# A change to a kernel

A Trainium2 kernel in Tile. Each change is traced through the code before it is run; then its result is given, and at the end why.

## The inputs

From the reference program:

~~~python
kernel_name = 'mk_flamingo_gated_d2_seqx_r8_d89b05'
~~~

The reference program's inputs, by name, type and shape:

~~~text
x: float32 [16, 64, 256]
ctx_2048: float32 [16, 64, 256]
mask_BxS2_ik0: int32 [16, 64]
g_xattn: float32 [2]
g_ffn: float32 [2]
L0_xattn_Wq: float32 [256, 256]
L0_xattn_bq: float32 [256]
L0_xattn_Wk: float32 [256, 256]
L0_xattn_bk: float32 [256]
L0_xattn_Wv: float32 [256, 256]
L0_xattn_bv: float32 [256]
L0_xattn_Wo: float32 [256, 256]
L0_xattn_bo: float32 [256]
L0_xattn_ln_gamma: float32 [256]
L0_xattn_ln_beta: float32 [256]
L0_xattn_residual_scale: float32 []
L0_ffn_rw1: float32 [256, 128]
L0_ffn_rw2: float32 [128, 8]
L0_ffn_w1: float32 [8, 256, 1024]
L0_ffn_b1: float32 [8, 1024]
L0_ffn_w2: float32 [8, 1024, 256]
L0_ffn_b2: float32 [8, 256]
L1_ffn_gate_weight: float32 [64, 256]
L1_ffn_inv_mapping: int32 [8, 8]
L1_ffn_mask_up_W: float32 [8, 256, 8]
L1_ffn_gate_W: float32 [8, 176, 256]
L1_ffn_gate_qa: float32 [8, 8, 8, 256]
L1_ffn_gate_qb: float32 [8, 8, 176, 8]
L1_ffn_gate_scale: float32 [8, 176]
L1_ffn_up_W: float32 [8, 176, 256]
L1_ffn_up_qa: float32 [8, 8, 8, 256]
L1_ffn_up_qb: float32 [8, 8, 176, 8]
L1_ffn_up_scale: float32 [8, 176]
L1_ffn_down_W: float32 [8, 256, 176]
L1_ffn_down_qa: float32 [8, 8, 8, 176]
L1_ffn_down_qb: float32 [8, 8, 256, 8]
L1_ffn_down_scale: float32 [8, 256]
L1_ffn_sh_gate_W: float32 [352, 256]
L1_ffn_sh_up_W: float32 [352, 256]
L1_ffn_sh_down_W: float32 [256, 352]
~~~

## The kernel

This version passes the check below. Parts that the changes do not touch are left out, as marked.

~~~python
from contextlib import ExitStack
import numpy as np
import concourse.bass as bass
import concourse.tile as tile
from concourse import mybir
from concourse.bass import ts
from concourse.masks import make_identity
from concourse._compat import with_exitstack
F32 = mybir.dt.float32
I32 = mybir.dt.int32
AF = mybir.ActivationFunctionType
ALU = mybir.AluOpType
AX = mybir.AxisListType
PSUM = bass.MemoryType.PSUM
DRAM = bass.MemoryType.DRAM
P = 128
B, S, H = 16, 64, 256
NT = B * S
NJ = NT // P
NB = NT // 512
NH, HD = 16, 16
HP = NH // 2
E0, I0 = 8, 1024
NM = I0 // P
# ... lines 25 to 32 left out
INORDER = {mybir.EngineType.PE, mybir.EngineType.DVE, mybir.EngineType.Activation}
WA_G, WA_U, WA_A, WA_QG, WA_QU, WA_N = 0, 352, 704, 960, 1136, 1312
WD_D, WD_A, WD_N = 0, 512, 640
WS_N = 2 * I1 + H
I2 = I1 - P
IB = 64 + I2
X_G, X_U, X_B, X_A, X_H = 0, 128, 256, 368, 496
X_Q, X_QB, X_N = 992, 1120, 1232
D_1, D_A1, D_2, D_A2, D_N = 0, 256, 320, 576, 640
# ... lines 42 to 47 stand in the diff
        self.short = short
        self.ntl = 20 if short else E0 + 2 * NT // P
        self.nfirst = 14 if short else E0 + NT // P
        self.more = self.ntl - E0
        self.groups = [(0, 2), (2, 4), (4, 6), (6, 8)] if short else [(0, 4), (4, 8)]
        self.tag = "s" if short else "g"
@with_exitstack
def flamingo(ctx: ExitStack, tc: tile.TileContext, a, out):
    nc = tc.nc
    flag = ctx.enter_context(tc.tile_pool(name="flag", bufs=1))
    wrong = flag.tile([P, 1], I32, tag="wrong", name="wrong")
    network(tc, a, out, Plan(True), wrong)
    again = nc.values_load(wrong[0:1, 0:1], min_val=0, max_val=1)
# ... lines 61 to 63 left out
def network(ctx: ExitStack, tc: tile.TileContext, a, out, plan, wrong):
    nc = tc.nc
    v, g, s, pe = nc.vector, nc.gpsimd, nc.scalar, nc.tensor
    const = ctx.enter_context(tc.tile_pool(name="const", bufs=1))
    per = ctx.enter_context(tc.tile_pool(name="per", bufs=1))
    sm = ctx.enter_context(tc.tile_pool(name="sm", bufs=3))
    ps_mm = ctx.enter_context(tc.tile_pool(name="ps_mm", bufs=4, space=PSUM))
    ps_o = ctx.enter_context(tc.tile_pool(name="ps_o", bufs=2, space=PSUM))
    ps_x = ctx.enter_context(tc.tile_pool(name="ps_x", bufs=1, space=PSUM))
    def mm():
        return ps_mm.tile([P, 512], F32, tag="mm", name="mm")
    def po():
        return ps_o.tile([P, 512], F32, tag="po", name="po")
    rt = ctx.enter_context(tc.tile_pool(name="rt", bufs=1))
    dram = ctx.enter_context(tc.tile_pool(name="dram", bufs=1, space=DRAM))
    front = ctx.enter_context(ExitStack())
    x = [per.tile([P, H], F32, tag=f"x{j}", name=f"x{j}") for j in range(NJ)]
    wa = front.enter_context(tc.tile_pool(name="wa", bufs=1))
# ... lines 82 to 105 left out
    ident = const.tile([P, P], F32, tag="ident", name="ident")
# ... lines 107 to 111 left out
    ones = const.tile([P, P], F32, tag="ones", name="ones")
# ... lines 113 to 115 left out
    m8, rev8, iota, umask = cst[:, 0:8], cst[:, 8:16], cst[:, 16:17], cst[:, 17:81]
# ... lines 117 to 122 left out
    tgx0, tgx1, tgf0, tgf1 = (tg[:, i : i + 1] for i in range(4))
    rs = const.tile([P, 1], F32, tag="rs", name="rs")
    v.tensor_scalar(rs, sc[:, 0:1], 0.0, 0.3, ALU.max, ALU.min)
    kept = tc.keep_in_program_order
# ... lines 127 to 142 left out
    def layernorm_parts(dsts, srcs, local=False):
# ... lines 144 to 146 left out
        for i, src in enumerate(srcs):
            st = sm.tile([P, 6], F32, tag="st", name="st")
# ... lines 149 to 158 left out
    def transposed(dst, tiles, keep=False):
        n = len(tiles)
        for c in range(2):
            p = mm()
            for i, t in enumerate(tiles):
                ins = pe.transpose(p[:, ts(i, P)], t[:, ts(c, P)], ident)
# ... lines 165 to 169 left out
    xs = dram.tile([E0 * CAP + P, HX], F32, tag="xs", name="xs")
    ys = dram.tile([2 * NT + plan.ntl * P, H], F32, tag="ys", name="ys")
# ... lines 172 to 176 left out
    low = rt.tile([P, 2 * E0, 2 * E0], F32, tag="low", name="low")
    thr = rt.tile([P, 8], F32, tag="thr", name="thr")
    eidx = rt.tile([P, 2 * E0], F32, tag="eidx", name="eidx")
    erow = rt.tile([P, E0], F32, tag="erow", name="erow")
    til = rt.tile([P, plan.more], F32, tag="til", name="til")
    spare = rt.tile([P, plan.ntl], F32, tag="spare", name="spare")
# ... lines 183 to 196 left out
    masks = rt.tile([P, NJ, 2, E0], F32, tag="masks", name="masks")
# ... lines 198 to 200 left out
    upto = rt.tile([P, len(plan.groups), E0], F32, tag="upto", name="upto")
    puts = []
    mk = rt.tile([P, NJ, 2], F32, tag="mk", name="mk")
    own = rt.tile([P, len(plan.groups), 2, E0], F32, tag="own", name="own")
    bad = rt.tile([P, 1], F32, tag="bad", name="bad")
    srow = rt.tile([P, NJ, 2], I32, tag="srow", name="srow")
    fr = front.enter_context(tc.tile_pool(name="fr", bufs=1))
    xna = fr.tile([P, 2, NJ, HX], F32, tag="xna", name="xna")
    xn0 = [[xna[:, k, j] for j in range(NJ)] for k in range(2)]
    def router(q):
        j0, j1 = plan.groups[q]
        js, nj = slice(j0, j1), j1 - j0
        def t4(n, *shape):
            return fr.tile([P, *(shape or (nj, E0))], F32, tag=f"{n}{nj}", name=n)
        def col(t):
            return t.unsqueeze(2).to_broadcast([P, nj, E0])
# ... lines 217 to 237 left out
        for k in range(2):
# ... lines 239 to 244 left out
            v.tensor_tensor(mask, eq, col(zz), ALU.is_equal)
            if k == 0:
                v.copy_predicated(left, mask.bitcast(I32), low1.unsqueeze(1).to_broadcast([P, nj, E0]))
        m2 = t4("m2")
        v.tensor_tensor(m2, masks[:, js, 0, :], masks[:, js, 1, :], ALU.add)
        v.tensor_reduce(own[:, q], masks[:, js].rearrange("p j k e -> p k e j"), AX.X, ALU.add)
        yield
        pe.matmul(pk, tri, m2, start=True, stop=False)
        if q:
            pe.matmul(pk, ones, upto[:, q - 1].unsqueeze(1).to_broadcast([P, nj, E0]), start=False, stop=False)
        for d in range(1, nj):
            pe.matmul(pk[:, d:nj, :], ones, m2[:, 0 : nj - d, :], start=False, stop=d == nj - 1)
        at = t4("at")
        v.scalar_tensor_tensor(at, pk, float(1 - P), erow.unsqueeze(1).to_broadcast([P, nj, E0]), ALU.add, ALU.add)
        ww = t4("ww", nj, 2, E0)
        v.tensor_tensor(ww, masks[:, js], at.unsqueeze(2).to_broadcast([P, nj, 2, E0]), ALU.mult)
        sf = t4("sf", nj, 2)
        v.tensor_reduce(sf, ww, AX.X, ALU.add)
        v.tensor_copy(srow[:, js], sf)
        v.tensor_tensor(upto[:, q], own[:, q, 0], own[:, q, 1], ALU.add)
        if q:
            v.tensor_tensor(upto[:, q], upto[:, q], upto[:, q - 1], ALU.add)
        def send(j, k):
            put = g.indirect_dma_start(
                out=xs,
                out_offset=bass.IndirectOffsetOnAxis(ap=srow[:, j, k : k + 1], axis=0),
                in_=xn0[k][j],
                in_offset=None,
            )
            if plan.short:
                kept(put)
            tc.declare_no_dep(put.ins, group="put" + plan.tag, reason="rows of their own")
            tc.add_to_no_dep_group("put" + plan.tag, put.ins)
        for j in range(j0, j1):
            for k in range(2):
                puts.append((send, j, k))
        yield
    def router_weights():
        d, z = fr.tile([P, NJ, E0], F32, tag="rd", name="rd"), fr.tile([P, NJ, 2], F32, tag="rz", name="rz")
        v.tensor_tensor(d, lg, top[:, :, 0].unsqueeze(2).to_broadcast([P, NJ, E0]), ALU.subtract)
        v.tensor_tensor(z, top, top[:, :, 0].unsqueeze(2).to_broadcast([P, NJ, 2]), ALU.subtract)
        s.activation(d, d, AF.Exp)
        s.activation(z, z, AF.Exp)
        zz = fr.tile([P, NJ], F32, tag="rzz", name="rzz")
# ... lines 289 to 294 stand in the diff
        rows = wa.tile([P, 3, H], F32, tag="rows", name="rows")
        for i in range(3):
            nc.sync.dma_start(rows[:, i, :], a["rows"][i : i + 1, :].to_broadcast([P, H]))
        mi = wa.tile([P, B], I32, tag="mi", name="mi")
        nc.sync.dma_start(mi, a["maskT"])
        mf = wa.tile([P, B], F32, tag="mf", name="mf")
        v.tensor_copy(mf, mi)
        att = wa.tile([P, B], F32, tag="att", name="att")
        v.tensor_scalar(att, mf, 0.5, None, ALU.is_gt)
        nb = wa.tile([P, B], F32, tag="nb", name="nb")
        v.tensor_scalar(nb, att, -1.0, 50.0, ALU.add, ALU.mult)
        zero = wa.tile([P, 4 * HX], F32, tag="zero", name="zero")
        g.memset(zero, 0.0)
        fills = [(xs[r : r + 4 * P], 4 * HX) for r in range(0, E0 * CAP, 4 * P)] + [(xs[E0 * CAP :], HX)]
        if plan.short:
            fills += [(ys[r : r + 4 * P], 4 * H) for r in range(0, 2 * NT, 4 * P)]
        def zeros(n=None):
            for d, w in fills[:n]:
                kept(nc.sync.dma_start(d.rearrange("(p i) d -> p (i d)", p=P), zero[:, :w]))
            del fills[:n]
        def general():
            def clean(dst, src, n):
                fin = tmp.tile([P, 512], F32, tag="fin", name="fin")[:, :n]
                lo = tmp.tile([P, 512], F32, tag="lo", name="lo")[:, :n]
                hi = tmp.tile([P, 512], F32, tag="hi", name="hi")[:, :n]
                v.tensor_scalar(fin, src, 0.0, 0.0, ALU.mult, ALU.is_equal)
                v.tensor_scalar(lo, src, 0.0, -LIM, ALU.min, ALU.max)
                v.tensor_scalar(hi, src, 0.0, LIM, ALU.max, ALU.min)
                v.tensor_tensor(dst, lo, hi, ALU.add)
                v.copy_predicated(dst, fin.bitcast(I32), src)
            zeros()
            router_constants()
            for q in range(NB):
                js = range(4 * q, 4 * q + 4)
                tok = ts(q, 512)
                atT = wk.tile([P, 2, 512], F32, tag="atT", name="atT")
                for c in range(2):
                    clean(atT[:, c, :], ctxT[:, c, tok], 512)
                kT = wk.tile([P, 2, 512], F32, tag="kT", name="kT")
                for i in range(2):
                    p = mm()
                    for k in range(2):
                        pe.matmul(p, wts["WkT"][:, k, ts(i, P)], atT[:, k, :], start=k == 0, stop=k == 1)
                    raw = tmp.tile([P, 512], F32, tag="raw", name="raw")
# ... lines 339 to 369 left out
                hts = []
                xns = [tmp.tile([P, H], F32, tag="xn", name="xn", bufs=4) for j in js]
                layernorm(xns, [x[j] for j in js])
                for xn in xns:
                    ht = wk.tile([P, H], F32, tag="ht", name="ht", bufs=4)
# ... lines 375 to 386 left out
                def scores(jj):
# ... lines 388 to 396 left out
                    for b2 in range(2):
# ... lines 398 to 409 left out
                        lo = tmp.tile([P, 512], F32, tag="slo", name="slo")
# ... lines 411 to 413 left out
                        ex = tmp.tile([P, HP, S], F32, tag="ex", name="ex", bufs=4)
# ... lines 415 to 473 left out
        def short():
# ... lines 475 to 548 left out
                exs[j] = ex = tmp.tile([P, 2, 512], F32, tag="ex", name="ex", bufs=3)
# ... lines 550 to 562 left out
            def attend(j):
                ex = exs.pop(j).rearrange("p b (h q) -> p b h q", q=S)
# ... lines 565 to 578 left out
                v.tensor_tensor(
                    cx.rearrange("p (h d) -> p h d", d=HD),
                    pav[:, :, 0:HD],
                    z.unsqueeze(2).to_broadcast([P, NH, HD]),
                    ALU.mult,
                )
            def turned(j):
                cts[j] = cxT = tmp.tile([P, 2, P], F32, tag="cxT", name="cxT")
                p = mm()
                cx = cxs.pop(j)
                for c in range(2):
                    pe.transpose(p[:, ts(c, P)], cx[:, ts(c, P)], ident)
                s.copy(cxT.rearrange("p c t -> p (c t)"), p[:, :H])
            def result(j):
                cxT = cts.pop(j)
                pd = po()[:, :H]
                pe.matmul(pd, ones[0:1, :], rows[0:1, 0, :], start=True, stop=False)
                for k in range(2):
                    pe.matmul(pd, cxT[:, k, :], wts["WoT"][:, k, :], start=False, stop=k == 1)
                st6 = sm.tile([P, 6], F32, tag="st", name="st")
# ... lines 599 to 603 left out
                d2 = tmp.tile([P, H], F32, tag="d2", name="d2")
                v.scalar_tensor_tensor(d2, pd, dmv[:, j, 0:1], tgg, ALU.subtract, ALU.mult)
                v.scalar_tensor_tensor(x[j], d2, r, x[j], ALU.mult, ALU.add)
            for q in range(NB):
                Vs[q] = V = wk.tile([P, 8, HP, 2, 17], F32, tag="V", name="V")
# ... lines 609 to 615 left out
            queries_of(0)
            cleared(0)
            spread(0)
            cleared(1)
            normed_of(1)
            keys_of(1)
            values_of(1)
            queries_of(1)
# ... lines 624 to 644 stand in the diff
                        scores(j)
                    if j == NJ:
                        spreads.close()
                    if j > 1:
                        turned(j - 2)
                    if 0 < j <= NJ:
                        attend(j - 1)
                    go(before.get(j, ()))
# ... lines 653 to 659 stand in the diff
            v.tensor_scalar(okd, dmv[:, :, 1], 1.0e30, None, ALU.is_lt)
            v.tensor_tensor(okk, okk, okd, ALU.add)
            v.tensor_reduce(bad, okk, AX.X, ALU.add)
            v.tensor_scalar(bad, bad, -1.0, 16.0, ALU.mult, ALU.add)
        if plan.short:
# ... lines 665 to 675 stand in the diff
        vs[q] = t = ck.tile([P, 8, HP, 34], F32, tag="V", name="V", bufs=1)
        nc.sync.dma_start(t, a["v1"][:, ts(q, 8)])
    kb = ck.tile([P, 2, 8, 2 * P], F32, tag="kb", name="kb", bufs=1)
    def cleared_keys(c):
        g.memset(kb[:, c], 0.0)
    def keys(j):
        for h in range(8):
            r = ts(h, HD)
            nc.sync.dma_start(
                kb[r, :, h, :],
                a["ctxT"].rearrange("(c p) t -> p c t", p=P)[r, :, j * P : (j + 2) * P],
            )
    yks = {}
    def outputs(q):
        for k in range(2):
            yks[q, k] = yk = ct.tile([P, 4, H], F32, tag=f"yk{k}", name=f"yk{k}", bufs=1)
            r = NT * k + 512 * q
            nc.sync.dma_start(yk, ys[r : r + 512, :].rearrange("(j p) d -> p j d", p=P))
    def normed(j, n=1):
        t = [ct.tile([P, H], F32, tag="xn", name="xn", bufs=5) for i in range(n)]
        xns.update(enumerate(t, j))
        return layernorm_parts(t, x[j : j + n])
    def attention_inputs(q):
        work = []
        for j in range(4 * q, 4 * q + 4):
            for k in range(2):
                ins = v.scalar_tensor_tensor(x[j], yks[q, k][:, j % 4, :], mg[:, j, k : k + 1], x[j], ALU.mult, ALU.add)
                if j > 3 and k == 0:
                    kept(ins)
            work.append(normed(j))
            next(work[-1])
            if len(work) > 1:
                next(work[-2], None)
        next(work[-1], None)
    def turned(j, dst):
        p = mm()
        xn = xns.pop(j)
        for c in range(2):
            pe.transpose(p[:, ts(c, P)], xn[:, ts(c, P)], ident)
        s.copy(dst, p[:, :H].rearrange("p (c t) -> p c t", c=2))
# ... lines 716 to 736 left out
        exs[j] = ex = ct.tile([P, NH, S], F32, tag="ex", name="ex", bufs=3)
# ... lines 738 to 809 left out
    def gate(q):
        def big(n, w=E1):
            return gr.tile([P, 4, w], F32, tag=n, name=n)
        def col(t, w, k):
            return t.unsqueeze(2).to_broadcast([P, w, k])
# ... lines 815 to 831 left out
        v.tensor_tensor(wdn, pe64, rest[:, :, 0:E1], ALU.subtract)
        yield
        p = mm()
        for i in range(4):
            pe.transpose(p[:E1, ts(i, P)], wdn[:, i, :], ident)
        wT = gr.tile([E1, 512], F32, tag="wT", name="wT", bufs=1)
        s.copy(wT, p[:E1, :])
        yield
        pf = po()
# ... lines 841 to 845 left out
        fk = fl.rearrange("p j (f k) -> p (j f) k", k=K1)
        sl = gr.tile([P, 4 * F1], F32, tag=f"scl{q}", name=f"scl{q}")
        v.tensor_reduce(sl, fk, AX.X, ALU.add)
# ... lines 849 to 851 left out
        v.tensor_scalar(so, fl, 0.0, -1.0e9, ALU.is_equal, ALU.mult)
        v.tensor_tensor(so, so, fl, ALU.add)
        z = sm.tile([P, 4 * F1], F32, tag="z32", name="z32")
        v.tensor_reduce(z, sk, AX.X, ALU.max)
        v.tensor_tensor(sk, sk, col(z, 4 * F1, K1), ALU.subtract)
        s.activation(so, so, AF.Exp)
        yield
        v.tensor_reduce(z, sk, AX.X, ALU.add)
        v.reciprocal(z, z)
        v.tensor_tensor(sk, sk, col(z, 4 * F1, K1), ALU.mult)
        yield
        p = mm()
        for i in range(4):
            pe.transpose(p[:E1, ts(i, P)], so[:, i, :], ident)
        t = gr.tile([P, 512], F32, tag=f"sT{q}", name=f"sT{q}")
        for i in range(2):
            s.copy(t[E1 * i : E1 * i + E1], p[:E1, :])
# ... lines 869 to 1070 stand in the diff
            attention_inputs(0)
            turn(t - 1)
            fetch(t + 2)
            queries(0)
            queries(1)
            u = up(t + 1)
            next(u)
            scores(0)
            next(u)
            d = down(t)
            next(d)
            weighted(0)
            scores(1)
            keys(2)
            both(d)
            fetch(t + 3)
            queries(2)
            folded(0, 0)
            u = up(t + 2)
            next(u)
# ... lines 1091 to 1094 left out
            next(u)
            attend(0, 1)
            queries(3)
            d = down(t + 1)
            next(d)
# ... lines 1100 to 1102 left out
            both(d)
            attend(1, 0)
            folded(1, 1)
            u = up(t + 3)
            next(u)
# ... lines 1108 to 1110 left out
            next(u)
            attend(2, 0)
            folded(2, 1)
            d = down(t + 2)
            next(d)
            attend(2, 1)
            folded(3, 0)
            both(d)
            attend(3, 0)
            folded(3, 1)
            for j in range(3):
                gate_inputs(j)
            attend(3, 1)
            d = down(t + 3)
            next(d)
            for j in range(3):
                logits(j)
# ... lines 1128 to 1133 stand in the diff
        hp = st.enter_context(tc.tile_pool(name="gh", bufs=5, side="right", reuse_waits="tile"))
        steps = [(q, f) for q in range(NB) for f in range(F1)]
        acc = [wk.tile([P, H], F32, tag=f"acc{j}", name=f"acc{j}") for j in range(NJ)]
        wxs = [wk.tile([P, X_N], F32, tag=f"wx{i}", name=f"wx{i}") for i in range(3)]
        for t in wxs:
            for o in (X_B, X_H + X_B, X_QB):
                g.memset(t[:, o + I2 : o + 64], 0.0)
        packs = {}
        def weights(n):
            q, f = steps[n]
            wx = wxs[n % 3]
            src = a["wx"][f]
            dst = wx[:, : 2 * X_H].rearrange("p (k c) -> p k c", k=2)
            for at, o, ob in ((WA_G, X_G, X_B), (WA_U, X_U, X_B + 64)):
                t = src[:, at : at + 2 * I1].rearrange("p (k i) -> p k i", k=2)
                nc.sync.dma_start(dst[:, :, o : o + P], t[:, :, :P])
                nc.sync.dma_start(dst[:, :, ob : ob + I2], t[:, :, P:])
            nc.sync.dma_start(dst[:, :, X_A:], src[:, WA_A:WA_QG].rearrange("p (k i) -> p k i", k=2))
            for h, at, ob in ((slice(0, KR), WA_QG, X_QB), (slice(KR, P), WA_QU, X_QB + 64)):
                nc.sync.dma_start(wx[h, X_Q:X_QB], src[h, at : at + P])
                nc.sync.dma_start(wx[:, ob : ob + I2], src[:, at + P : at + I1])
            wd = wp.tile([P, D_N], F32, tag="wd", name="wd", bufs=5)
            src = a["wd"][f]
            for o, at, w in ((0, WD_D, H), (D_A1, WD_A, KR)):
                nc.sync.dma_start(wd[:IC, o : o + w], src[:, at : at + w])
                nc.sync.dma_start(wd[IC:, o : o + w], src[: P - IC, at + w : at + 2 * w])
                nc.sync.dma_start(wd[64:IB, D_2 + o : D_2 + o + w], src[P - IC :, at + w : at + 2 * w])
            nc.sync.dma_start(wd[:KR, D_2:D_A2], a["wb"][f, :, :H])
            wm = wp.tile([P, P], F32, tag="wm", name="wm")
            for c in range(2):
                nc.sync.dma_start(wm[E1 * c : E1 * c + E1], a["wb"][f, :, H + c * P : H + c * P + P])
            ws = wp.tile([P, WS_N], F32, tag="ws", name="ws")
            nc.sync.dma_start(ws, a["ws"][f : f + 1, :].to_broadcast([P, WS_N]))
            for h, o in ((slice(0, KR), 0), (slice(KR, P), I1)):
                g.tensor_tensor(wx[h, X_Q:X_QB], wx[h, X_Q:X_QB], ws[h, o : o + P], ALU.mult)
                ob = X_QB + 64 * (o > 0)
                g.tensor_tensor(wx[:, ob : ob + I2], wx[:, ob : ob + I2], ws[:, o + P : o + I1], ALU.mult)
            g.tensor_tensor(wd[:KR, D_2:D_A2], wd[:KR, D_2:D_A2], ws[:KR, 2 * I1 :], ALU.mult)
            packs[n] = wx, wd, wm
        def shared(q):
            sh = wk.tile([P, 3, 512], F32, tag="sh", name="sh")
            for n, (i0, w) in enumerate(SH):
                pg, pu = mm(), mm()
# ... lines 1177 to 1201 left out
        def inputs(n):
# ... lines 1203 to 1206 left out
            for c in range(2):
                h = slice(E1 * c, E1 * c + E1)
                ins = pe.matmul(p[:, c, :], wm[h, :], sT[q][h, :], start=True, stop=True)
# ... lines 1210 to 1212 left out
        def up(n):
            wx, wd, wm = packs[n]
            wr, xe = wrs[n], xes.pop(n)
            def part(p, o, w):
                for k in range(2):
                    pe.matmul(p[:w], wx[:, k * X_H + o : k * X_H + o + w], xe[:, k, :], start=k == 0, stop=False)
            pa = mm()
            for k in range(2):
                o = k * X_H + X_A
                pe.matmul(pa, wx[:, o : o + P], xe[:, k, :], start=k == 0, stop=k == 1)
            aw = hp.tile([P, 512], F32, tag="aw", name="aw", bufs=2)
            v.tensor_tensor(aw, pa, wr, ALU.mult)
            pg, pu, pb = mm(), mm(), mm()
            part(pg, X_G, P)
            part(pu, X_U, P)
            part(pb, X_B, IB)
            for p, h in ((pg, slice(0, KR)), (pu, slice(KR, P))):
                kept(pe.matmul(p, wx[h, X_Q:X_QB], aw[h, :], start=False, stop=True))
            if n + 1 < len(steps) and steps[n + 1][0] == steps[n][0]:
                inputs(n + 1)
            kept(pe.matmul(pb[:IB], wx[:, X_QB:], aw, start=False, stop=True))
            h1s[n] = h1 = hp.tile([P, 512], F32, tag="h1", name="h1")
            d2s[n] = d2 = hp.tile([P, 512], F32, tag="d2", name="d2")
            s.activation(h1, pg, AF.Silu)
            v.tensor_tensor(h1, pu, h1, ALU.mult)
            s.activation(d2[64:IB], pb[:I2], AF.Silu)
            v.tensor_tensor(d2[64:IB], pb[64:IB], d2[64:IB], ALU.mult)
        def low(ns):
# ... lines 1241 to 1250 left out
        def down(n):
            q, f = steps[n]
            wd = packs.pop(n)[1]
            h1, d2 = h1s.pop(n), d2s.pop(n)
            for i in range(4):
                j = 4 * q + i
                p = po()
                pe.matmul(p[:, :H], h1[:, ts(i, P)], wd[:, D_1:D_A1], start=True, stop=False)
                pe.matmul(p[:, :H], d2[:IB, ts(i, P)], wd[:IB, D_2:D_A2], start=False, stop=True)
                o = i * F1 + f
                v.scalar_tensor_tensor(acc[j], p[:, :H], scl[q][:, o : o + 1], acc[j], ALU.mult, ALU.add)
                if f == F1 - 1:
                    v.scalar_tensor_tensor(x[j], acc[j], tgf1, x[j], ALU.mult, ALU.add)
                    store(j, x[j])
# ... lines 1265 to 1275 left out
        between = {
# ... lines 1277 to 1289 left out
        with tc.manual_schedule(engines=INORDER):
# ... lines 1291 to 1334 left out
def _arrays(i):
    perm = np.array([(2 * hp + q) * HD + d for q in range(2) for hp in range(HP) for d in range(HD)])
    tok = np.ascontiguousarray
    ctx = i["ctx_2048"]
# ... lines 1339 to 1414 left out
~~~

## The check

Each version is built for the chip and then run in the instruction-level simulator with its race detector on. The run must end, and the outputs must be finite and agree with the reference within bounds. A version can fail by a data race, a semaphore race, a deadlock, NaN or inf, wrong values, a read of memory that it has not written, or a refusal by the build. The simulator fills memory that was never written with NaN and refuses most reads of bytes that still belong to an earlier tile. Tile gives a tile its slot at its first write; tiles of one tag take their slots in the order in which the code first writes them, while other ready work may be reordered; a deadlock over slots is found when the kernel is built.

## Change 1, to the kernel above

~~~diff
--- before.py
+++ after.py
@@ -42,6 +42,7 @@
 CAP = NT + P
 FW = 4
 XG = 10
+EARLY = 3
 HX = H + 1
 class Plan:
     def __init__(self, short):
@@ -289,6 +290,35 @@
         v.tensor_reduce(zz, d, AX.X, ALU.add)
         v.reciprocal(zz, zz)
         v.tensor_tensor(mk, z, zz.unsqueeze(2).to_broadcast([P, NJ, 2]), ALU.mult)
+    tiles, later = {}, []
+    mg = rt.tile([P, NJ, 2], F32, tag="mg", name="mg")
+    if plan.short:
+        perm = rt.tile([P, E0], I32, tag="perm", name="perm")
+        prow = rt.tile([P, E0], I32, tag="prow", name="prow")
+        eix = rt.tile([P, EARLY], I32, tag="eix", name="eix")
+        turn8 = rt.tile([E0, E0], F32, tag="turn8", name="turn8")
+        full = rt.tile([P, 1], F32, tag="full", name="full")
+    def ranked():
+        def t8(n, *shape):
+            return fr.tile([P, *shape, E0], F32, tag=n, name=n)
+        p = po()[:, :E0]
+        pe.matmul(p, ones, upto[:, 1], start=True, stop=True)
+        key, enough, rank, which = t8("key"), t8("enough"), t8("rank"), t8("which")
+        over = t8("over", E0)
+        v.scalar_tensor_tensor(key, p, float(E0), rev8, ALU.mult, ALU.add)
+        e3 = [P, E0, E0]
+        v.tensor_tensor(over, key.unsqueeze(1).to_broadcast(e3), key.unsqueeze(2).to_broadcast(e3), ALU.is_gt)
+        v.tensor_reduce(rank, over, AX.X, ALU.add)
+        i8 = eidx[:, :E0]
+        v.tensor_tensor(over, rank.unsqueeze(1).to_broadcast(e3), i8.unsqueeze(2).to_broadcast(e3), ALU.is_equal)
+        v.tensor_tensor(over, over, i8.unsqueeze(1).to_broadcast(e3), ALU.mult)
+        v.tensor_reduce(which, over, AX.X, ALU.add)
+        v.tensor_scalar(eix, which[:, :EARLY], float(CAP), iota, ALU.mult, ALU.add)
+        v.tensor_copy(perm, which)
+        v.tensor_scalar(prow, which, float(CAP), None, ALU.mult)
+        v.tensor_scalar(turn8, rank[:E0, :], iota[:E0, :], None, ALU.is_equal)
+        v.tensor_scalar(enough, key, 8.0 * (P - 1), None, ALU.is_ge)
+        v.tensor_reduce(full, enough, AX.X, ALU.add)
     with ExitStack() as st:
         wk = st.enter_context(tc.tile_pool(name="wk", bufs=2))
         tmp = st.enter_context(tc.tile_pool(name="tmp", bufs=2))
@@ -624,21 +654,32 @@
             spread(1)
             zeros()
             r = [router(i) for i in range(len(plan.groups))]
+            def early():
+                for t in range(EARLY):
+                    tiles[t] = xg = rt.tile([P, HX], F32, tag=f"xg{t}", name=f"xg{t}")
+                    kept(
+                        g.indirect_dma_start(
+                            out=xg,
+                            out_offset=None,
+                            in_=xs,
+                            in_offset=bass.IndirectOffsetOnAxis(ap=eix[:, t : t + 1], axis=0),
+                        )
+                    )
             def send(n):
                 for put, *jk in puts[:n]:
                     put(*jk)
                 del puts[:n]
-            before = {5: [0], 6: [0], 7: [0, (2,), 1], 8: [1]}
-            behind = {
-                3: [0], 5: [0, 1], 7: [1, (1,), 2, (1,)],
-                9: [1, (2,), 2, 2, 3, (2,), 2, 2, (4,), 3, 3, 3, 3, (4,)],
-            }
+            before = {5: [0], 7: [1, (2,)], 8: [1, ranked, (2,)]}
+            behind = {3: [0], 4: [0], 5: [0, 1], 6: [0, 1], 7: [1, 2, (2,)], 8: [2, (2,)], 9: [2, 3, early]}
             def go(pieces):
                 for i in pieces:
                     if isinstance(i, tuple):
                         send(*i)
+                    elif callable(i):
+                        i()
                     else:
                         next(r[i])
+            later.append(go)
             with tc.manual_schedule(engines={mybir.EngineType.PE}):
                 for j in range(NJ + 2):
                     if j < NJ:
@@ -653,7 +694,6 @@
                     if j > 1:
                         result(j - 2)
                     go(behind.get(j, ()))
-            router_weights()
             okk = wa.tile([P, 8], F32, tag="okk", name="okk")
             v.tensor_scalar(okk, kq, 1.0e30, None, ALU.is_lt)
             okd = wa.tile([P, NJ], F32, tag="okd", name="okd")
@@ -665,11 +705,255 @@
             short()
         else:
             general()
+    moe = ctx.enter_context(ExitStack())
+    if moe:
+        st = moe
+        fw = st.enter_context(tc.tile_pool(name="fw", bufs=FW, side="right", reuse_waits="tile"))
+        wk = st.enter_context(tc.tile_pool(name="fk", bufs=1, side="right"))
+        hp = st.enter_context(tc.tile_pool(name="fh", bufs=2, side="right"))
+        tmp = st.enter_context(tc.tile_pool(name="ft", bufs=3, side="right"))
+        def fk(n, *shape, dt=F32):
+            return wk.tile([P, *shape], dt, tag=n, name=n)
+        cnt, act = fk("cnt", 2, 2, E0), fk("act", 2, E0)
+        eti, xrow = fk("eti", plan.more, dt=I32), fk("xrow", plan.more, dt=I32)
+        coef = fk("coef", NJ, 2, E0)
+        def tables():
+            pc = po()[:, : 4 * E0].rearrange("p (h k e) -> p h k e", h=2, e=E0)
+            n = len(plan.groups)
+            for q in range(n // 2):
+                pe.matmul(pc[:, 0], ones, own[:, q], start=q == 0, stop=q == n // 2 - 1)
+            for q in range(n):
+                pe.matmul(pc[:, 1], ones, own[:, q], start=q == 0, stop=q == n - 1)
+            v.tensor_copy(cnt, pc)
+            v.tensor_scalar(act, cnt[:, 1], 0.5, None, ALU.is_gt)
+            n = fk("n", 2, E0)
+            v.tensor_tensor(n, cnt[:, :, 0], cnt[:, :, 1], ALU.add)
+            ge = fk("ge", 2, E0, 8)
+            v.tensor_tensor(
+                ge,
+                n.unsqueeze(3).to_broadcast([P, 2, E0, 8]),
+                thr.unsqueeze(1).unsqueeze(1).to_broadcast([P, 2, E0, 8]),
+                ALU.is_ge,
+            )
+            nt = fk("nt", 2, E0)
+            v.tensor_reduce(nt, ge, AX.X, ALU.add)
+            v.tensor_tensor(nt[:, 1], nt[:, 1], nt[:, 0], ALU.subtract)
+            ntf = nt.rearrange("p h e -> p (h e)")
+            lo = fk("lo", 2 * E0, 2 * E0)
+            v.tensor_tensor(lo, ntf.unsqueeze(1).to_broadcast([P, 2 * E0, 2 * E0]), low, ALU.mult)
+            t0 = fk("t0", 2 * E0)
+            v.tensor_reduce(t0, lo, AX.X, ALU.add)
+            row0 = fk("row0", 2, E0)
+            v.tensor_copy(row0[:, 0], erow)
+            v.scalar_tensor_tensor(row0[:, 1], nt[:, 0], float(P), erow, ALU.mult, ALU.add)
+            row0f = row0.rearrange("p h e -> p (h e)")
+            v.scalar_tensor_tensor(row0f, t0, -float(P), row0f, ALU.mult, ALU.add)
+            te = fk("te", 2 * E0)
+            v.tensor_tensor(te, t0, ntf, ALU.add)
+            if plan.short:
+                ex = fk("ex", 4)
+                v.tensor_scalar(ex[:, 0:1], te[:, 2 * E0 - 1 :], plan.more + 0.5, None, ALU.is_gt)
+                v.tensor_scalar(ex[:, 1:2], te[:, E0 - 1 : E0], plan.nfirst - E0 + 0.5, None, ALU.is_gt)
+                pb = po()
+                pe.matmul(pb[:, 0:1], ones, bad, start=True, stop=True)
+                v.tensor_scalar(ex[:, 2:3], pb[:, 0:1], 0.5, None, ALU.is_gt)
+                v.tensor_scalar(ex[:, 3:4], full, EARLY - 0.5, None, ALU.is_lt)
+                anyof = fk("anyof", 1)
+                v.tensor_reduce(anyof, ex, AX.X, ALU.max)
+                v.tensor_copy(wrong, anyof)
+            all16 = [P, plan.more, 2 * E0]
+            tb = til.unsqueeze(2).to_broadcast(all16)
+            has, done = fk("has", plan.more, 2 * E0), fk("done", plan.more, 2 * E0)
+            v.tensor_tensor(has, tb, t0.unsqueeze(1).to_broadcast(all16), ALU.is_ge)
+            v.tensor_tensor(done, tb, te.unsqueeze(1).to_broadcast(all16), ALU.is_ge)
+            v.tensor_tensor(has, has, done, ALU.subtract)
+            et, rw, got = fk("et", plan.more), fk("rw", plan.more), fk("got", plan.more)
+            v.tensor_reduce(got, has, AX.X, ALU.add)
+            v.tensor_tensor(done, has, eidx.unsqueeze(1).to_broadcast(all16), ALU.mult)
+            v.tensor_reduce(et, done, AX.X, ALU.add)
+            v.tensor_copy(eti, et)
+            v.tensor_tensor(done, has, row0f.unsqueeze(1).to_broadcast(all16), ALU.mult)
+            v.tensor_reduce(rw, done, AX.X, ALU.add)
+            v.tensor_tensor(et, til, got, ALU.mult)
+            v.scalar_tensor_tensor(rw, et, float(P), rw, ALU.mult, ALU.add)
+            v.tensor_scalar(got, got, -float(E0 * CAP), float(E0 * CAP), ALU.mult, ALU.add)
+            v.tensor_tensor(xrow, rw, got, ALU.add)
+            v.tensor_scalar(mg, mk, tgf0, None, ALU.mult)
+            c0, c1 = fk("c0", NJ, E0), fk("c1", NJ, E0)
+            def col(k):
+                return mk[:, :, k].unsqueeze(2).to_broadcast([P, NJ, E0])
+            v.tensor_tensor(c0, masks[:, :, 0, :], col(0), ALU.mult)
+            v.tensor_tensor(c1, masks[:, :, 1, :], col(1), ALU.mult)
+            v.tensor_tensor(coef[:, :, 1, :], c0, c1, ALU.add)
+            for k, t in enumerate((c0, c1)):
+                v.tensor_tensor(
+                    t, act[:, k, :].unsqueeze(1).to_broadcast([P, NJ, E0]), masks[:, :, k, :], ALU.subtract
+                )
+                v.tensor_tensor(t, t, col(k), ALU.mult)
+            v.tensor_tensor(coef[:, :, 0, :], c0, c1, ALU.add)
+            v.tensor_tensor(coef[:, :, 1, :], coef[:, :, 1, :], coef[:, :, 0, :], ALU.add)
+        packs = {}
+        def weights(t):
+            if t < E0 and plan.short:
+                e = bass.ds(nc.sync.value_load(perm[0:1, t : t + 1], min_val=0, max_val=E0 - 1), 1)
+            elif t < E0:
+                e = slice(t, t + 1)
+            else:
+                e = bass.ds(nc.sync.value_load(eti[0:1, t - E0 : t - E0 + 1], min_val=0, max_val=E0 - 1), 1)
+            w1 = fw.tile([P, 2, I0], F32, tag="w1", name="w1")
+            nc.sync.dma_start(w1, a["w1"].rearrange("e (k p) i -> e p k i", p=P)[e])
+            b1 = fw.tile([P, NM], F32, tag="b1", name="b1")
+            nc.sync.dma_start(b1, a["b1T"][:, e, :])
+            w2 = fw.tile([P, NM, H], F32, tag="w2", name="w2")
+            nc.sync.dma_start(w2, a["w2"].rearrange("e (m p) d -> e p m d", p=P)[e])
+            packs[t] = w1, b1, w2
+        def rows(t):
+            xg = tmp.tile([P, HX], F32, tag="xg", name="xg", bufs=XG + 1)
+            if t < E0 and plan.short:
+                r = nc.sync.value_load(prow[0:1, t : t + 1], min_val=0, max_val=(E0 - 1) * CAP)
+                nc.sync.dma_start(xg, xs[bass.ds(r, P), :])
+            elif t < E0:
+                nc.sync.dma_start(xg, xs[CAP * t : CAP * t + P, :])
+            else:
+                r = nc.sync.value_load(xrow[0:1, t - E0 : t - E0 + 1], min_val=0, max_val=E0 * CAP)
+                nc.sync.dma_start(xg, xs[bass.ds(r, P), :])
+            tiles[t] = xg
+        def fetch(t):
+            xg = tiles[t]
+            to = tmp.tile([P, 1], F32, tag="to", name="to", bufs=8)
+            v.tensor_scalar(to, xg[:, H:], 0.0, spare[:, t : t + 1], ALU.is_equal, ALU.mult)
+            yrow = tmp.tile([P, 1], I32, tag="yrow", name="yrow", bufs=8)
+            v.scalar_tensor_tensor(yrow, xg[:, H:], -1.0, to, ALU.add, ALU.add)
+            p = mm()
+            for c in range(2):
+                pe.transpose(p[:, ts(c, P)], xg[:, ts(c, P)], ident)
+            xt = tmp.tile([P, 2, P], F32, tag="xt", name="xt")
+            v.tensor_copy(xt.rearrange("p c t -> p (c t)"), p[:, :H])
+            tiles[t] = xt, yrow
+        hts = {}
+        def up(t):
+            xt, (w1, b1, w2) = tiles[t][0], packs[t]
+            hts[t] = ht = hp.tile([P, NM, P], F32, tag="ht", name="ht")
+            for m4 in range(2):
+                p = mm()
+                for i in range(4):
+                    m = 4 * m4 + i
+                    for k in range(2):
+                        pe.matmul(p[:, ts(i, P)], w1[:, k, ts(m, P)], xt[:, k, :], start=k == 0, stop=k == 1)
+                for i in range(4):
+                    m = 4 * m4 + i
+                    s.activation(ht[:, m, :], p[:, ts(i, P)], AF.Gelu, bias=b1[:, m : m + 1])
+                yield
+        def down(t):
+            ht, w2, (xt, yrow) = hts.pop(t), packs.pop(t)[2], tiles.pop(t)
+            p = po()
+            for m in range(NM):
+                pe.matmul(p[:, :H], ht[:, m, :], w2[:, m, :], start=m == 0, stop=m == NM - 1)
+                if m == NM // 2 - 1:
+                    yield
+            y = tmp.tile([P, H], F32, tag="y", name="y", bufs=5)
+            v.tensor_copy(y, p[:, :H])
+            put = g.indirect_dma_start(
+                out=ys, out_offset=bass.IndirectOffsetOnAxis(ap=yrow, axis=0), in_=y, in_offset=None
+            )
+            tc.declare_no_dep(put.ins, group="ret" + plan.tag, reason="rows of their own")
+            tc.add_to_no_dep_group("ret" + plan.tag, put.ins)
+            if t < E0:
+                nc.sync.dma_start((cry if plan.short else cr)[t : t + 1, :], y[0:1, :])
+            yield
+        def constants(js):
+            for j in js:
+                p = mm()
+                pe.transpose(p[: 2 * E0, :P], coef[:, j].rearrange("p k e -> p (k e)"), ident)
+                cT = tmp.tile([2 * E0, P], F32, tag="cT", name="cT")
+                s.copy(cT, p[: 2 * E0, :P])
+                p = po()
+                pe.matmul(p[:, :H], cT, cr, start=True, stop=True)
+                v.scalar_tensor_tensor(x[j], p[:, :H], tgf0, x[j], ALU.mult, ALU.add)
+        def own_rows():
+            if plan.short:
+                constant_rows()
+                p = mm()
+                pe.matmul(p[:E0, :H], turn8, cry, start=True, stop=True)
+                s.copy(cr[:E0, :], p[:E0, :H])
+        between = {
+            7: [lambda: cleared_keys(0)],
+            8: [lambda: cleared_keys(1)],
+            9: [own_rows, lambda: constants(range(0, 4)), lambda: values(0)],
+            10: [lambda: constants(range(4, 8)), lambda: keys(0)],
+            plan.nfirst - 1: [lambda: outputs(0)],
+        }
+        cr = wk.tile([2 * E0, H], F32, tag="cr", name="cr")
+        b2c = wk.tile([P, 2, 2 * E0], F32, tag="b2c", name="b2c")
+        cry = wk.tile([E0, H], F32, tag="cry", name="cry")
+        def constant_rows():
+            g.memset(b2c, 0.0)
+            for k in range(2):
+                nc.sync.dma_start(b2c[:, k, E0:], a["b2T"][ts(k, P), :])
+            p = mm()
+            for k in range(2):
+                pe.transpose(p[: 2 * E0, ts(k, P)], b2c[:, k, :], ident)
+            s.copy(cr, p[: 2 * E0, :H])
+        def both(work):
+            for _ in work:
+                pass
+        def turn(t):
+            fetch(t + 2)
+            both(up(t + 1))
+            both(down(t))
+            if t + XG < plan.ntl:
+                rows(t + XG)
+            if t + FW < plan.ntl:
+                weights(t + FW)
+            for f in between.get(t, ()):
+                f()
+        if plan.short:
+            go = later[0]
+            for t in range(FW):
+                weights(t)
+            with tc.manual_schedule(engines={mybir.EngineType.PE}):
+                go([2, 2, 3, 3])
+                fetch(0)
+                go([(4,), 3])
+                both(up(0))
+                go([3, (4,)])
+                for t in range(EARLY, E0):
+                    rows(t)
+                fetch(1)
+                fetch(2)
+                both(up(1))
+                both(down(0))
+                weights(FW)
+                both(up(2))
+                router_weights()
+                tables()
+                both(down(1))
+                weights(FW + 1)
+                d = down(2)
+                next(d)
+                fetch(3)
+                both(d)
+                weights(FW + 2)
+                fetch(4)
+                both(up(3))
+            for t in range(E0, XG + EARLY):
+                rows(t)
+            t0 = EARLY
+        else:
+            for t in range(FW):
+                weights(t)
+            constant_rows()
+            tables()
+            for t in range(XG):
+                rows(t)
+            fetch(0)
+            fetch(1)
+            both(up(0))
+            t0 = 0
     front.close()
     ck = ctx.enter_context(tc.tile_pool(name="ck", bufs=2))
     ct = ctx.enter_context(tc.tile_pool(name="ct", bufs=2))
     gr = ctx.enter_context(tc.tile_pool(name="gr", bufs=1))
-    mg = rt.tile([P, NJ, 2], F32, tag="mg", name="mg", bufs=1)
     future = umask.bitcast(I32).unsqueeze(1).to_broadcast([P, NH, S])
     vs, xns, exs = {}, {}, {}
     def values(q):
@@ -869,202 +1153,9 @@
         sT[q] = t
         nc.sync.dma_start(sTd[q], t[:E1])
         yield
-    with ExitStack() as st:
-        fw = st.enter_context(tc.tile_pool(name="fw", bufs=FW, side="right", reuse_waits="tile"))
-        wk = st.enter_context(tc.tile_pool(name="fk", bufs=1, side="right"))
-        hp = st.enter_context(tc.tile_pool(name="fh", bufs=2, side="right"))
-        tmp = st.enter_context(tc.tile_pool(name="ft", bufs=3, side="right"))
-        def fk(n, *shape, dt=F32):
-            return wk.tile([P, *shape], dt, tag=n, name=n)
-        pc = po()[:, : 4 * E0].rearrange("p (h k e) -> p h k e", h=2, e=E0)
-        n = len(plan.groups)
-        for q in range(n // 2):
-            pe.matmul(pc[:, 0], ones, own[:, q], start=q == 0, stop=q == n // 2 - 1)
-        for q in range(n):
-            pe.matmul(pc[:, 1], ones, own[:, q], start=q == 0, stop=q == n - 1)
-        cnt = fk("cnt", 2, 2, E0)
-        v.tensor_copy(cnt, pc)
-        act = fk("act", 2, E0)
-        v.tensor_scalar(act, cnt[:, 1], 0.5, None, ALU.is_gt)
-        n = fk("n", 2, E0)
-        v.tensor_tensor(n, cnt[:, :, 0], cnt[:, :, 1], ALU.add)
-        ge = fk("ge", 2, E0, 8)
-        v.tensor_tensor(
-            ge,
-            n.unsqueeze(3).to_broadcast([P, 2, E0, 8]),
-            thr.unsqueeze(1).unsqueeze(1).to_broadcast([P, 2, E0, 8]),
-            ALU.is_ge,
-        )
-        nt = fk("nt", 2, E0)
-        v.tensor_reduce(nt, ge, AX.X, ALU.add)
-        v.tensor_tensor(nt[:, 1], nt[:, 1], nt[:, 0], ALU.subtract)
-        ntf = nt.rearrange("p h e -> p (h e)")
-        lo = fk("lo", 2 * E0, 2 * E0)
-        v.tensor_tensor(lo, ntf.unsqueeze(1).to_broadcast([P, 2 * E0, 2 * E0]), low, ALU.mult)
-        t0 = fk("t0", 2 * E0)
-        v.tensor_reduce(t0, lo, AX.X, ALU.add)
-        row0 = fk("row0", 2, E0)
-        v.tensor_copy(row0[:, 0], erow)
-        v.scalar_tensor_tensor(row0[:, 1], nt[:, 0], float(P), erow, ALU.mult, ALU.add)
-        row0f = row0.rearrange("p h e -> p (h e)")
-        v.scalar_tensor_tensor(row0f, t0, -float(P), row0f, ALU.mult, ALU.add)
-        te = fk("te", 2 * E0)
-        v.tensor_tensor(te, t0, ntf, ALU.add)
-        if plan.short:
-            ex = fk("ex", 3)
-            v.tensor_scalar(ex[:, 0:1], te[:, 2 * E0 - 1 :], plan.more + 0.5, None, ALU.is_gt)
-            v.tensor_scalar(ex[:, 1:2], te[:, E0 - 1 : E0], plan.nfirst - E0 + 0.5, None, ALU.is_gt)
-            pb = po()
-            pe.matmul(pb[:, 0:1], ones, bad, start=True, stop=True)
-            v.tensor_scalar(ex[:, 2:3], pb[:, 0:1], 0.5, None, ALU.is_gt)
-            anyof = fk("anyof", 1)
-            v.tensor_reduce(anyof, ex, AX.X, ALU.max)
-            v.tensor_copy(wrong, anyof)
-        all16 = [P, plan.more, 2 * E0]
-        tb = til.unsqueeze(2).to_broadcast(all16)
-        has, done = fk("has", plan.more, 2 * E0), fk("done", plan.more, 2 * E0)
-        v.tensor_tensor(has, tb, t0.unsqueeze(1).to_broadcast(all16), ALU.is_ge)
-        v.tensor_tensor(done, tb, te.unsqueeze(1).to_broadcast(all16), ALU.is_ge)
-        v.tensor_tensor(has, has, done, ALU.subtract)
-        et, rw, got = fk("et", plan.more), fk("rw", plan.more), fk("got", plan.more)
-        v.tensor_reduce(got, has, AX.X, ALU.add)
-        v.tensor_tensor(done, has, eidx.unsqueeze(1).to_broadcast(all16), ALU.mult)
-        v.tensor_reduce(et, done, AX.X, ALU.add)
-        eti = fk("eti", plan.more, dt=I32)
-        v.tensor_copy(eti, et)
-        v.tensor_tensor(done, has, row0f.unsqueeze(1).to_broadcast(all16), ALU.mult)
-        v.tensor_reduce(rw, done, AX.X, ALU.add)
-        v.tensor_tensor(et, til, got, ALU.mult)
-        v.scalar_tensor_tensor(rw, et, float(P), rw, ALU.mult, ALU.add)
-        v.tensor_scalar(got, got, -float(E0 * CAP), float(E0 * CAP), ALU.mult, ALU.add)
-        xrow = fk("xrow", plan.more, dt=I32)
-        v.tensor_tensor(xrow, rw, got, ALU.add)
-        v.tensor_scalar(mg, mk, tgf0, None, ALU.mult)
-        coef = fk("coef", NJ, 2, E0)
-        c0, c1 = fk("c0", NJ, E0), fk("c1", NJ, E0)
-        def col(k):
-            return mk[:, :, k].unsqueeze(2).to_broadcast([P, NJ, E0])
-        v.tensor_tensor(c0, masks[:, :, 0, :], col(0), ALU.mult)
-        v.tensor_tensor(c1, masks[:, :, 1, :], col(1), ALU.mult)
-        v.tensor_tensor(coef[:, :, 1, :], c0, c1, ALU.add)
-        for k, t in enumerate((c0, c1)):
-            v.tensor_tensor(
-                t, act[:, k, :].unsqueeze(1).to_broadcast([P, NJ, E0]), masks[:, :, k, :], ALU.subtract
-            )
-            v.tensor_tensor(t, t, col(k), ALU.mult)
-        v.tensor_tensor(coef[:, :, 0, :], c0, c1, ALU.add)
-        v.tensor_tensor(coef[:, :, 1, :], coef[:, :, 1, :], coef[:, :, 0, :], ALU.add)
-        packs, tiles = {}, {}
-        def weights(t):
-            if t < E0:
-                e = slice(t, t + 1)
-            else:
-                e = bass.ds(nc.sync.value_load(eti[0:1, t - E0 : t - E0 + 1], min_val=0, max_val=E0 - 1), 1)
-            w1 = fw.tile([P, 2, I0], F32, tag="w1", name="w1")
-            nc.sync.dma_start(w1, a["w1"].rearrange("e (k p) i -> e p k i", p=P)[e])
-            b1 = fw.tile([P, NM], F32, tag="b1", name="b1")
-            nc.sync.dma_start(b1, a["b1T"][:, e, :])
-            w2 = fw.tile([P, NM, H], F32, tag="w2", name="w2")
-            nc.sync.dma_start(w2, a["w2"].rearrange("e (m p) d -> e p m d", p=P)[e])
-            packs[t] = w1, b1, w2
-        def rows(t):
-            xg = tmp.tile([P, HX], F32, tag="xg", name="xg", bufs=XG + 2)
-            if t < E0:
-                nc.sync.dma_start(xg, xs[CAP * t : CAP * t + P, :])
-            else:
-                r = nc.sync.value_load(xrow[0:1, t - E0 : t - E0 + 1], min_val=0, max_val=E0 * CAP)
-                nc.sync.dma_start(xg, xs[bass.ds(r, P), :])
-            tiles[t] = xg
-        def fetch(t):
-            xg = tiles[t]
-            to = tmp.tile([P, 1], F32, tag="to", name="to", bufs=8)
-            v.tensor_scalar(to, xg[:, H:], 0.0, spare[:, t : t + 1], ALU.is_equal, ALU.mult)
-            yrow = tmp.tile([P, 1], I32, tag="yrow", name="yrow", bufs=8)
-            v.scalar_tensor_tensor(yrow, xg[:, H:], -1.0, to, ALU.add, ALU.add)
-            p = mm()
-            for c in range(2):
-                pe.transpose(p[:, ts(c, P)], xg[:, ts(c, P)], ident)
-            xt = tmp.tile([P, 2, P], F32, tag="xt", name="xt")
-            v.tensor_copy(xt.rearrange("p c t -> p (c t)"), p[:, :H])
-            tiles[t] = xt, yrow
-        hts = {}
-        def up(t):
-            xt, (w1, b1, w2) = tiles[t][0], packs[t]
-            hts[t] = ht = hp.tile([P, NM, P], F32, tag="ht", name="ht")
-            for m4 in range(2):
-                p = mm()
-                for i in range(4):
-                    m = 4 * m4 + i
-                    for k in range(2):
-                        pe.matmul(p[:, ts(i, P)], w1[:, k, ts(m, P)], xt[:, k, :], start=k == 0, stop=k == 1)
-                for i in range(4):
-                    m = 4 * m4 + i
-                    s.activation(ht[:, m, :], p[:, ts(i, P)], AF.Gelu, bias=b1[:, m : m + 1])
-                yield
-        def down(t):
-            ht, w2, (xt, yrow) = hts.pop(t), packs.pop(t)[2], tiles.pop(t)
-            p = po()
-            for m in range(NM):
-                pe.matmul(p[:, :H], ht[:, m, :], w2[:, m, :], start=m == 0, stop=m == NM - 1)
-                if m == NM // 2 - 1:
-                    yield
-            y = tmp.tile([P, H], F32, tag="y", name="y", bufs=5)
-            v.tensor_copy(y, p[:, :H])
-            put = g.indirect_dma_start(
-                out=ys, out_offset=bass.IndirectOffsetOnAxis(ap=yrow, axis=0), in_=y, in_offset=None
-            )
-            tc.declare_no_dep(put.ins, group="ret" + plan.tag, reason="rows of their own")
-            tc.add_to_no_dep_group("ret" + plan.tag, put.ins)
-            if t < E0:
-                nc.sync.dma_start(cr[t : t + 1, :], y[0:1, :])
-            yield
-        def constants(js):
-            for j in js:
-                p = mm()
-                pe.transpose(p[: 2 * E0, :P], coef[:, j].rearrange("p k e -> p (k e)"), ident)
-                cT = tmp.tile([2 * E0, P], F32, tag="cT", name="cT")
-                s.copy(cT, p[: 2 * E0, :P])
-                p = po()
-                pe.matmul(p[:, :H], cT, cr, start=True, stop=True)
-                v.scalar_tensor_tensor(x[j], p[:, :H], tgf0, x[j], ALU.mult, ALU.add)
-        between = {
-            7: [lambda: cleared_keys(0)],
-            8: [lambda: cleared_keys(1)],
-            9: [lambda: constants(range(0, 4)), lambda: values(0)],
-            10: [lambda: constants(range(4, 8)), lambda: keys(0)],
-            plan.nfirst - 1: [lambda: outputs(0)],
-        }
-        for t in range(FW):
-            weights(t)
-        b2c = wk.tile([P, 2, 2 * E0], F32, tag="b2c", name="b2c")
-        g.memset(b2c, 0.0)
-        for k in range(2):
-            nc.sync.dma_start(b2c[:, k, E0:], a["b2T"][ts(k, P), :])
-        cr = wk.tile([2 * E0, H], F32, tag="cr", name="cr")
-        p = mm()
-        for k in range(2):
-            pe.transpose(p[: 2 * E0, ts(k, P)], b2c[:, k, :], ident)
-        s.copy(cr, p[: 2 * E0, :H])
-        for t in range(XG):
-            rows(t)
-        fetch(0)
-        fetch(1)
-        def both(work):
-            for _ in work:
-                pass
-        both(up(0))
-        def turn(t):
-            fetch(t + 2)
-            both(up(t + 1))
-            both(down(t))
-            if t + XG < plan.ntl:
-                rows(t + XG)
-            if t + FW < plan.ntl:
-                weights(t + FW)
-            for f in between.get(t, ()):
-                f()
+    if moe:
         t = plan.ntl - 4
-        for i in range(t - 2):
+        for i in range(t0, t - 2):
             turn(i)
         with tc.manual_schedule(engines=INORDER):
             turn(t - 2)
@@ -1128,6 +1219,7 @@
             both(d)
             gate_inputs(3)
             logits(3)
+    moe.close()
     with ExitStack() as st:
         wk = st.enter_context(tc.tile_pool(name="gk", bufs=1, side="right", reuse_waits="tile"))
         wp = st.enter_context(tc.tile_pool(name="gw", bufs=3, side="right", reuse_waits="tile"))
~~~

### Trace

1. The hunks in order.
   - `EARLY = 3` is added.
   - After `router_weights`, the hunk adds `tiles`, `later`, an earlier `mg`, the rt tiles `perm`, `prow`, `eix`, `turn8`, `full`, and `ranked()`.
   - In `short()`, it adds `early()` (three gathers from `xs` into `xg0..xg2`) and new `before`/`behind` lists. `router_weights()` moves out.
   - The first MoE stage moves ahead of `front.close()`. It is held in `moe`, with tables in `tables()`, permuted experts, `cry`, `own_rows`, and `xg` bufs 12 to 11.
   - The old block is removed, turns run from `t0`, and `moe.close()` is added.

2. Router step counts: does every generator still get five steps?
   - r0: behind 3, behind 4, before 5, behind 5, behind 6, so 5.
   - r1: behind 5, behind 6, before 7, behind 7, before 8, so 5.
   - r2: behind 7, 8, 9, then `go([2, 2, 3, 3])` gives two more, so 5.
   - r3: behind 9, two in that list, one in `[(4,), 3]`, one in `[3, (4,)]`, so 5.
   - The old lists also gave five each.
   - The `fr` tags have one slot and all groups have nj 2. `m2` of r1 is written in its fourth step (behind 7), after r0's fifth (behind 6). r2's fourth and fifth steps precede r3's second. The overlap of neighbours stays at r(q+1) starting after r(q)'s third or fourth step, as the printed `m2` use permits. Lines 217 to 237 are left out.

3. Sends: are all first-half rows written before the gather?
   - r0's four puts exist after behind 6. Two go at before 7 and two at behind 7.
   - r1's four exist at before 8, where two go; the other two go at behind 8.
   - `early` runs at the end of behind 9, after eight puts, which are groups 0 and 1. Groups 2 and 3 follow through `(4,)` and `(4,)`, making 16.
   - The no-dependency group names only puts. The gather is not in it, so it waits for earlier puts, and later puts wait for the gather as a write after a read. The Trainium skill's DMA page says the same queue gives no such order and a completion wait is needed; the tracked read and write of `xs` supply one.

4. Can a gathered tile lack tokens that arrive later?
   - `at = pk + (1 - P) + erow`. `rw` uses `erow` as the start of an expert's second tile, so erow is CAP·e + P, and the first token lands at CAP·e + 1.
   - Row 0 stays zero and feeds `y[0:1, :]`. A full first tile is therefore 127 tokens.
   - `key = 8·count + rev8`, tested against 8·127 = 1016. If rev8 is at most 7, count 127 gives at least 1016 and count 126 at most 1015. For rev8 at most 7, the threshold that looked one short is exact.
   - `full` below 2.5 sets `ex[:, 3:4]`, hence `wrong`, and the general plan runs again. Where that test is exact, the fallback covers an unlucky draw.

5. Permutation, by indices.
   - `over[a,b] = key[b] > key[a]`, and the sum over b is the rank of a. Keys are distinct through rev8.
   - The second `over[t,e]` is rank[e] == t, times e, summed: which[t] is the expert at rank t.
   - `eix = which·CAP + iota`, at most 7·1152 + 127 = 8191, inside 8·1152 + 128 = 9344 rows.
   - `prow` has the same base, and `weights(t)` takes `perm[t]`. Data and weights agree.
   - `turn8[t,e] = (rank[e] == t)`, so `turn8.T @ cry` gives cry[rank[e]] for row e. Operands [8,8] and [8,256] start at partition 0, which is legal.

6. Who writes `cr`, `cry` and `turn8` before the first read?
   - `cry` rows 0 to 7 come from down(0..7). `own_rows` is in `between[9]`, listed before `constants`.
   - `constant_rows` writes all 16 rows of `cr`, then `s.copy(cr[:E0, :], ...)` replaces the first eight.
   - In the general plan `constant_rows()` precedes the turns, so its zero rows do not overwrite results.
   - `perm`, `eix`, `turn8` and `full` are written in `ranked` at before 8, after r1's fifth step wrote `upto[:, 1]`.

7. The prologue trips.
   - Short plan: fetch 0 to 4, up 0 to 3, down 0 to 2, and weights 0 to 6 are issued.
   - The first turn is 3: fetch(5), up(4), down(3), rows(13), weights(7). Rows 3 to 7 and 8 to 12 were issued, so 13 is next. The last rows is 19 at turn 9.
   - At most ten `xg` tiles of 11 are written even if none is freed. `xg0..xg2` have their own rt slots.
   - `ht` has two slots: up(2) comes after down(0), and up(3) after down(2). `xt` has three: fetch(3) follows up(2).
   - `fw` has four: weights(4) follows down(0), weights(5) down(1), weights(6) down(2).
   - PE order is fixed here. fetch(0) needs the gather, which needs the eight puts and `eix`, all from earlier PE work. No PE instruction waits for a later one.

8. Tables, moved: are inputs ready?
   - `router_weights()` precedes `tables()` and follows all five steps of r3, so `lg`, `top` and `own` are complete. Its `fr` tiles are open until `front.close()`.
   - `bad` is written inside `short()`. `eti` and `xrow` are first loaded by rows(8) and weights(8), after `tables()`.
   - `po` has two banks. `ranked`'s bank is freed by the `key` operation, `pc` by `tensor_copy(cnt, pc)`, and `pb` by the `ex` test, none needing later PE work. Each VectorE operation has one PSUM tensor input, as the Trainium skill's PSUM page requires.

9. Names and pools.
   - `if moe:` tests an ExitStack, which is true.
   - `tmp` and `wk` are rebound while r2 and r3 are unfinished. The printed router lines use `fr` alone.
   - `turn` calls `cleared_keys`, `values`, `keys` and `outputs` only from turn 7, after they are defined.
   - `moe` pools are on the right side, so `front.close()` pops the left side in order.

10. Space: `front` now lives beside the MoE pools.
    - Those take about 66 KiB (`fw`), 8 (`ht`), 13 (`xg`), 10 (other `ft`) and about 10 (`fk`), near 110 KiB.
    - `xna` is 16.4 KiB, `x` 8 KiB and `zero` 4.0 KiB, and the attention pools are closed. Unseen `wa` and `const` tiles prevent a total, but some 50 KiB appear free.
    - rt grows about 4 KiB for every phase. Nothing printed reaches the limit.

11. Late consumers: `outputs(0)` stays at turn 13 and needs first-half rows from the first 14 tiles. All eight experts' first tiles are included in any order, and the excess tests for `nfirst` are kept. `range(3, 14)` includes turn 13.

12. Forecast: no fault is found. The riskiest new access is the gather of `xs` between the two halves of the puts. It is closed by its position after eight puts, the tracked dependency, and, for rev8 at most 7, the `full` test in `ex[:, 3:4]`. The remaining doubt is space and the unseen router lines.

Verdict before the run: it passes the check (chance of passing: 77 in 100).

### Result

The version passed the check.

## Why change 1 passed

A near version read memory that it had not written, or went out of bounds:

~~~text
RuntimeError: Attempt to read data for sbuf tensor xrow_1284 (id: 271) accessed memory that's potentially conflicting with
  - qb_203 (line 517, id: 67)
~~~

From that version to this one:

~~~diff
--- before.py
+++ after.py
@@ -918,5 +918,5 @@
                 both(up(0))
                 go([3, (4,)])
-                for t in range(EARLY, XG):
+                for t in range(EARLY, E0):
                     rows(t)
                 fetch(1)
@@ -937,5 +937,5 @@
                 fetch(4)
                 both(up(3))
-            for t in range(XG, XG + 3):
+            for t in range(E0, XG + EARLY):
                 rows(t)
             t0 = EARLY
~~~

The place that could break most easily is the row index of tiles 8 and up. `rows(t)` with `t >= E0` does `nc.sync.value_load(xrow[0:1, t - E0 : t - E0 + 1], ...)`, and `xrow` is written only inside `tables()`, by `v.tensor_tensor(xrow, rw, got, ALU.add)`.

In the passing version the prologue runs `for t in range(EARLY, E0)`, which is t = 3 to 7. In the short plan these read `prow`, which `ranked` wrote. `tables()` follows, and only then does `for t in range(E0, XG + EARLY)` run t = 8 to 12.

The near version used `range(EARLY, XG)`, t = 3 to 9, before `tables()`. So `rows(8)` and `rows(9)` loaded `xrow` before any write; `rows(8)`, reading `xrow[0:1, 0:1]`, is likely the load refused. By the stated check, a tile gets its slot at its first write. The message fits: a read of `xrow_1284` met bytes of `qb_203`, an earlier tile. A dependency tracker cannot order a read behind a write that the code issues later.

Weights keep the same rule: the prologue stops at `weights(FW + 2)`, pack 6, and `weights(8)`, the first to read `eti`, comes in turn 4.

On a chip. No chip run of this version is shown, and a pass in the simulator leaves that open.

The trace in hindsight. The forecast was right. Step 8 decided it: "first loaded by rows(8) and weights(8), after `tables()`". Step 12 ranked the gather of `xs` as riskiest instead.

Step 7 is false in "At most ten `xg` tiles of 11 are written even if none is freed". Ten are written in the prologue (3 to 12) and seven more in the turns (13 to 19), 17 in all; reuse works because `fetch(3)` precedes `rows(14)`.

Step 10 is false in "13 (`xg`)": 11 × 1028 bytes is 11.0 KiB. "about 10 (`fk`)" is about 7, so "near 110 KiB" is about 100. "rt grows about 4 KiB" is about 3.1 before padding. "about 66 KiB (`fw`)" is 64.1 (4 × 16416 bytes), and `xna`'s "16.4 KiB" is 16.1 (16448 bytes).

The pass settles the open space doubt and, for the simulator, the unseen router lines. The 50 KiB free was a guess.

To carry over. When a prologue of loads is moved ahead of the code that computes their indices, find the first loop trip that takes the computed-index branch, here t = `E0`, and check that the index tile's write is issued before it.
